# A change to a kernel

A Trainium2 kernel in Tile for eight cores. Each change is traced through the code before it is run; then its result is given, and at the end why.

## The inputs

From the reference program:

~~~python
kernel_name = 'mk_macaron_d1_jaxref_r8_f6351e'
~~~

The reference program's inputs, by name, type and shape, before any split over the cores:

~~~text
L0_attn_x: bfloat16 [32, 256, 128]
L0_attn_W_in: bfloat16 [128, 512]
L0_attn_b_in: bfloat16 [512]
L0_attn_conv_w: bfloat16 [256, 1, 4]
L0_attn_conv_b: bfloat16 [256]
L0_attn_W_xp: bfloat16 [256, 32]
L0_attn_b_xp: bfloat16 [32]
L0_attn_W_dt: bfloat16 [256, 256]
L0_attn_b_dt: bfloat16 [256]
L0_attn_A_log: bfloat16 [256, 16]
L0_attn_D_skip: bfloat16 [256]
L0_attn_W_out: bfloat16 [256, 128]
L0_attn_b_out: bfloat16 [128]
L0_attn_alpha: bfloat16 [128]
L0_attn_beta: bfloat16 [128]
L0_ffn_Wg: bfloat16 [128, 8]
L0_ffn_W1: bfloat16 [8, 128, 176]
L0_ffn_W2: bfloat16 [8, 128, 176]
L0_ffn_W3: bfloat16 [8, 176, 128]
L0_ffn_Ws1: bfloat16 [128, 352]
L0_ffn_Ws2: bfloat16 [128, 352]
L0_ffn_Ws3: bfloat16 [352, 128]
~~~

## The kernel

This version passes the check below. Parts that the changes do not touch are left out, as marked.

~~~python
import contextlib
import itertools
import concourse.bass as bass
from concourse import mybir
AF = mybir.ActivationFunctionType
ALU = mybir.AluOpType
AX = mybir.AxisListType
BF = mybir.dt.bfloat16
F32 = mybir.dt.float32
C = 128
E = 8
H = 176
HS = 352
HE = E * H
HT = HE + HS
NJ = 14
DI = 256
NS = 16
HALF = 512
QTR = 256
GROUPS = [list(range(8))]
ORDER = [11, 12, 13] + list(range(11))
def input_shard_spec():
    return {"L0_attn_x": (("core_a", "core_b", "hbm"), None, None)}
def _pieces():
    out = []
    for j in range(11):
        lo, hi = j * 128, (j + 1) * 128
        es = [e for e in range(E) if e * H < hi and (e + 1) * H > lo]
        out.append([(e, max(lo, e * H), min(hi, (e + 1) * H)) for e in es])
    return out
def _run(*gens):
    live = [[g, n] for g, n in gens]
    while live:
        for it in list(live):
            for _ in range(it[1]):
                try:
                    next(it[0])
                except StopIteration:
                    live.remove(it)
                    break
def kernel(tc, ins, outs):
    nc = tc.nc
    out = outs[0]
    I = {k.replace("L0_attn_", "").replace("L0_ffn_", "f_"): v for k, v in ins.items()}
    pieces = _pieces()
    ctx = contextlib.ExitStack()
    with ctx:
        K = ctx.enter_context(tc.sbuf_pool(name="const", bufs=1))
        W = ctx.enter_context(tc.sbuf_pool(name="work", bufs=2))
        PS = ctx.enter_context(tc.psum_pool(name="ps", bufs=4))
        def bank(tag, bufs):
            return lambda name: PS.tile([128, HALF], F32, name=name, tag=tag, bufs=bufs)
        mmtile, xtile, acctile, smtile = bank("mm", 2), bank("x", 2), bank("acc", 2), bank("sm", 2)
        def urgent(on=True):
            return tc.high_priority() if on else contextlib.nullcontext()
        NOSYNC = mybir.DependencyInfo(mybir.DependencyClass.NoSync, mybir.DependencyReason.DATA)
        def after(later, earlier):
            tc.add_manual_dep(later.ins, earlier.ins.name, NOSYNC, reason="engine order")
        xtm = K.tile([128, 4, 2, C], BF, name="xtm")
# ... lines 61 to 63 left out
        wg = K.tile([128, E], BF, name="wg")
        w1 = K.tile([128, HT], BF, name="w1")
        w2 = K.tile([128, HT], BF, name="w2")
        w3 = K.tile([128, NJ, C], BF, name="w3")
        alog = K.tile([128, 2, NS], BF, name="alog")
# ... lines 69 to 80 left out
        ident = K.tile([128, 128], BF, name="ident")
        identf = K.tile([128, 128], F32, name="identf")
        pexp = K.tile([128, 16], F32, name="pexp")
        ones = K.tile([1, QTR], BF, name="ones")
        wgf = K.tile([128, E], F32, name="wgf")
        warm = K.tile([1, 8], F32, name="warm")
        acol = K.tile([128, 2, NS], F32, name="acol")
# ... lines 88 to 90 left out
        wsrc = K.tile([128, 128], BF, name="wsrc")
        nc.vector.memset(wsrc[:], 0.0)
        def keep_warm(n, src, tile):
            heat = tile("heat")
            for _ in range(n):
                nc.tensor.matmul(heat[:].rearrange("p (r f) -> p r f", r=4), lhsT=src, rhs=src[:, None, :].to_broadcast((128, 4, 128)),
                                 start=True, stop=True)
# ... lines 98 to 104 left out
        ident2 = K.tile([128, 128], BF, name="ident2")
# ... lines 106 to 108 left out
        w2p = K.tile([128, len(bpieces), 128], BF, name="w2p")
# ... lines 110 to 115 left out
        def build_w2p():
            nc.gpsimd.memset(w2p[:], 0.0)
            nc.vector.tensor_copy(wgf[:], wg[:])
            yield
            for i, (j, (e, lo, hi)) in enumerate(bpieces):
                nc.gpsimd.tensor_copy(w2p[:, i, lo - j * 128:hi - j * 128], w2[:, lo:hi])
                if i % 4 == 3:
                    yield
        M = {}
        def mamba_consts():
            win = K.tile([128, 2 * DI], BF, name="win")
            nc.sync.dma_start(out=win[:], in_=I["W_in"][:, :])
            cwT = K.tile([4, DI], BF, name="cwT")
            nc.gpsimd.dma_start(out=cwT[:], in_=I["conv_w"][:, 0, :].rearrange("d k -> k d"))
            bin4 = K.tile([4, DI], BF, name="bin4")
            nc.sync.dma_start(out=bin4[:], in_=I["b_in"][None, 0:DI].to_broadcast((4, DI)))
            rows = K.tile([8, 128], BF, name="rows")
            for r, ap in ((0, I["b_in"][DI:2 * DI]), (2, I["conv_b"][:]), (4, I["b_dt"][:]), (6, I["D_skip"][:])):
                nc.sync.dma_start(out=rows[r:r + 2, :], in_=ap.rearrange("(k p) -> k p", p=128))
            ab = K.tile([128, 2, C], BF, name="ab")
            nc.sync.dma_start(out=ab[:, 0, :], in_=I["alpha"][None, :].to_broadcast((128, C)))
            nc.sync.dma_start(out=ab[:, 1, :], in_=I["beta"][None, :].to_broadcast((128, C)))
            wxp = K.tile([128, 2, 2 * NS], BF, name="wxp")
            nc.sync.dma_start(out=wxp[:], in_=I["W_xp"][:, :].rearrange("(k p) d -> p k d", p=128))
            wdt = K.tile([128, 2, DI], BF, name="wdt")
            nc.sync.dma_start(out=wdt[:], in_=I["W_dt"][:, :].rearrange("(k p) d -> p k d", p=128))
            bxp = K.tile([1, 2 * NS], BF, name="bxp")
            nc.sync.dma_start(out=bxp[:], in_=I["b_xp"][None, :])
            wout = K.tile([128, 2, C], BF, name="wout")
            nc.sync.dma_start(out=wout[:], in_=I["W_out"][:, :].rearrange("(k p) d -> p k d", p=128))
            bout = K.tile([1, C], BF, name="bout")
            nc.sync.dma_start(out=bout[:], in_=I["b_out"][None, :])
            yield
            cmask = K.tile([4, 2, 2, 128], BF, name="cmask")
            nc.gpsimd.memset(cmask[:], 1.0)
            nc.gpsimd.affine_select(out=cmask[:], in_=cmask[:], pattern=[[1, 2], [0, 2], [2, 128]],
                                    compare_op=ALU.is_ge, fill=0.0, base=-3, channel_multiplier=1)
            yield
            cps = smtile("cps")
            nc.tensor.matmul(cps[:, 0:8], lhsT=rows[:, :], rhs=ident[:8, :8], start=True, stop=True)
            cols = K.tile([128, 8], F32, name="cols")
            nc.vector.tensor_copy(cols[:], cps[:, 0:8])
            dD = K.tile([128, 2, 128], BF, name="dD")
            for k in range(2):
                nc.vector.tensor_scalar(dD[:, k, :], ident[:], cols[:, 6 + k:7 + k], None, ALU.mult)
            yield
            wk = K.tile([128, 4, DI], BF, name="wk")
            for k in range(4):
                cwb = smtile("cwb")
                nc.tensor.matmul(cwb[:, :DI], lhsT=ident[:4, k:k + 1].to_broadcast((4, 128)), rhs=cwT[:], start=True, stop=True)
                nc.vector.tensor_tensor(wk[:, k, :], cwb[:, :DI], win[:, :DI], ALU.mult)
                yield
            cwb4 = K.tile([4, DI], BF, name="cwb4")
            after(nc.vector.tensor_tensor(cwb4[:], cwT[:], bin4[:], ALU.mult), M["wt"])
            alf = ab[:, 0, :]
            ca = K.tile([128, 128], BF, name="ca")
            woa = K.tile([128, 2, C], BF, name="woa")
            boa = K.tile([1, C], BF, name="boa")
            wom = K.tile([128, 3], F32, name="wom")
            nc.vector.tensor_reduce(wom[:, 0:2], wout[:], AX.X, ALU.add)
            nc.vector.tensor_reduce(wom[0:1, 2:3], bout[:], AX.X, ALU.add)
            nc.vector.tensor_scalar(wom[:, 0:2], wom[:, 0:2], 1.0 / C, None, ALU.mult)
            nc.vector.tensor_scalar(wom[0:1, 2:3], wom[0:1, 2:3], 1.0 / C, None, ALU.mult)
            for k in range(2):
                nc.vector.scalar_tensor_tensor(woa[:, k, :], wout[:, k, :], wom[:, k:k + 1], alf, ALU.subtract, ALU.mult)
            nc.vector.scalar_tensor_tensor(boa[:], bout[:], wom[0:1, 2:3], alf[0:1], ALU.subtract, ALU.mult)
            nc.vector.scalar_tensor_tensor(ca[:], ident[:], 1.0 / C, alf, ALU.subtract, ALU.mult)
            yield
            M.update(ca=ca, woa=woa, boa=boa, win=win, wk=wk, cwb4=cwb4, cmask=cmask, cols=cols, dD=dD, wxp=wxp, wdt=wdt, bxp=bxp,
                     wout=wout, bout=bout, ab=ab)
            yield
        def token_stats(src, mamba):
            T = len(src)
            bn = W.tile([128, T, 6], F32, name="bn%d" % T)
            mv = W.tile([128, T, 2], F32, name="mv%d" % T)
            for t in range(T):
                nc.vector.bn_stats(out=bn[:, t, :], in_=src[t])
            for t in range(T):
                nc.vector.bn_aggr(out=mv[:, t, :], in_=bn[:, t, :])
            rs = W.tile([128, T], F32, name="rs%d" % T)
            if mamba:
                nc.vector.tensor_scalar(rs[:], mv[:, :, 1], 128.0 / 127.0, None, ALU.mult)
                nc.gpsimd.tensor_tensor(rs[:], rs[:], pexp[:, 8:8 + T], ALU.pow)
            else:
                nc.vector.tensor_scalar(rs[:], mv[:, :, 1], 1e-5, None, ALU.add)
                nc.gpsimd.tensor_tensor(rs[:], rs[:], pexp[:, 0:T], ALU.pow)
            return mv, rs
        def scaled_act(dst, src, mv, rs):
            nm = W.tile([128, 4], F32, name="nm")
            nc.vector.scalar_tensor_tensor(nm[:], mv[:, :, 0], -1.0, rs, ALU.mult, ALU.mult)
            for t in range(len(src)):
                nc.scalar.activation(dst[:, t, :], src[t], AF.Identity, bias=nm[:, t:t + 1], scale=rs[:, t:t + 1])
        def scaled(dst, src, mv, rs):
            for t in range(len(src)):
                nc.vector.tensor_scalar(dst[:, t, :], src[t], mv[:, t, 0:1], rs[:, t:t + 1], ALU.subtract, ALU.mult)
        def ln_ffn(hs, f, act=False):
            if f == 0:
                src = [xtm[:, 2 * h + b, p, :] for h in hs for p in range(2) for b in range(2)]
            else:
                src = [st[h]["x2"][:, t, :] for h in hs for t in range(4)]
            T = len(src)
            tag = {} if T == 4 else dict(tag="aoe", bufs=3)
            xnt = W.tile([128, T, C], F32, name="xnt", **(tag or dict(bufs=1)))
            mv, rs = token_stats(src, False)
            yield
            if T == 8:
                scaled(xnt, src[:4], mv, rs)
                scaled_act(xnt[:, 4:], src[4:], mv[:, 4:], rs[:, 4:])
            else:
                (scaled_act if act else scaled)(xnt, src, mv, rs[:])
            yield
            tag = {} if T == 4 else dict(tag="a2t", bufs=3)
            xnf = W.tile([128, T, C], F32, name="xnf", **(tag or dict(bufs=1)))
            tps = []
            for i, h in enumerate(hs):
                tp = smtile("tp")
                tps.append(tp)
                for t in range(4):
                    nc.tensor.matmul(tp[:, t * 128:(t + 1) * 128], lhsT=xnt[:, 4 * i + t, :], rhs=identf[:],
                                     start=True, stop=True)
            yield
            for i, h in enumerate(hs):
                xn = W.tile([128, HALF], BF, name="xn")
                if act:
                    nc.scalar.activation(xn[:], tps[i][:], AF.Copy)
                else:
# ... lines 242 to 246 left out
        def router(hs, f, xnf):
            T = 4 * len(hs)
# ... lines 249 to 252 left out
            L = W.tile([128, T, E], F32, name="L%d" % T, bufs=1)
            nc.vector.tensor_copy(L[:], lg[:, :T * E].rearrange("p (t e) -> p t e", e=E))
            mx = W.tile([128, T, E], F32, name="mx%d" % T, bufs=1)
            for t in range(T):
                nc.vector.max(mx[:, t, :], L[:, t, :])
            sm = W.tile([128, T, 1], F32, name="sm%d" % T, bufs=1)
            nc.vector.tensor_tensor(sm[:], mx[:, :, 0:1], mx[:, :, 1:2], ALU.add)
            dl = W.tile([128, T, E], F32, name="dl%d" % T, bufs=1)
            nc.vector.scalar_tensor_tensor(dl[:], L[:], 2.0, sm[:].to_broadcast((128, T, E)), ALU.mult, ALU.subtract)
            yield
            th = W.tile([128, T, E], F32, name="th%d" % T, bufs=1)
            nc.scalar.activation(th[:], dl[:], AF.Tanh, scale=0.5)
            mk = W.tile([128, T, E], F32, name="mk%d" % T, bufs=1)
# ... lines 266 to 268 left out
            wt = W.tile([128, T, E], BF, name="wt%d" % T, bufs=1)
            M["wt"] = nc.vector.tensor_tensor(wt[:], th[:], mk[:], ALU.mult)
            yield
            for i, h in enumerate(hs):
# ... lines 273 to 276 left out
                wts = W.tile([E, HALF], BF, name="wts")
                nc.scalar.activation(wts[:], wtp[:E, :], AF.Copy)
                st[h]["f%d" % f]["wts"] = wts
            yield
        def gated(h, f, gate):
            res = st[h]["f%d" % f]
            xn, wts = res["xn"][:], res["wts"]
            xe = W.tile([128, E, HALF], BF, name="xe", tag="b8", bufs=4)
            res["xe"] = xe
            def broadcast(e, pool):
                wb = smtile("wb")
                nc.tensor.matmul(wb[:], lhsT=ident[:E, e:e + 1].to_broadcast((E, 128)), rhs=wts[:], start=True, stop=True)
                if pool:
                    wbs = W.tile([128, HALF], BF, name="wbs", tag="be")
                    nc.scalar.activation(wbs[:], wb[:], AF.Copy)
                    nc.gpsimd.tensor_tensor(xe[:, e, :], wbs[:], xn, ALU.mult)
                else:
                    nc.vector.tensor_tensor(xe[:, e, :], wb[:], xn, ALU.mult)
            if gate == "pe":
                for e in range(E):
                    broadcast(e, e in (3, 5, 7))
                    yield
                return
            wd = nc.dram_tensor("wdram_%d%d" % (f, h), [E, HALF], BF)
            nc.sync.dma_start(out=wd[:, :], in_=wts[:])
            wbc = W.tile([128, E, HALF], BF, name="wbc", tag="b8", bufs=4)
            nc.sync.dma_start(out=wbc[:], in_=wd[None, :, :].to_broadcast((128, E, HALF)))
            yield
            e0 = 0
            if gate == "mix":
                for e in range(2):
                    broadcast(e, False)
                    yield
                e0 = 2
            eng, step = (nc.gpsimd, 1) if gate == "pool" else (nc.vector, 2)
            for e in range(e0, E, step):
                eng.tensor_tensor(xe[:, e:e + step, :], wbc[:, e:e + step, :],
                                  xn[:, None, :].to_broadcast((128, step, HALF)), ALU.mult)
                yield
        st = [dict() for _ in range(2)]
        def ffn(h, f):
            s = st[h]
            res = s["f%d" % f]
            xn = res["xn"][:]
            hid = res.get("hid")
            if hid is None:
                hid = res["hid"] = W.tile([128, NJ, HALF], BF, name="hid", tag="b16", bufs=2)
            o = acctile("fo")
            if f == 0:
                for t, (p, b) in enumerate(((0, 0), (0, 1), (1, 0), (1, 1))):
                    nc.tensor.matmul(o[:, t * 128:(t + 1) * 128], lhsT=ident2[:], rhs=xtm[:, 2 * h + b, p, :],
                                     start=t == 0, stop=False)
            pend = []
            def w3mm(i, j):
                m = 96 if j == 13 else 128
                for t in range(4):
                    nc.tensor.matmul(o[:, t * 128:(t + 1) * 128], lhsT=hid[:m, j, t * 128:(t + 1) * 128],
                                     rhs=w3[:m, j, :], start=f == 1 and i == 0 and t == 0,
                                     stop=i == NJ - 1 and t == 3)
            sils = {}
            def first(i):
                j = ORDER[i]
                m = 96 if j == 13 else 128
                a1 = mmtile("a1")
                nc.tensor.matmul(a1[:m, :], lhsT=w1[:, j * 128:j * 128 + m], rhs=xn, start=True, stop=True)
                sils[j] = W.tile([128, HALF], F32, name="sil", bufs=6)
                st[h]["silu"] = nc.scalar.activation(sils[j][:m, :], a1[:m, :], AF.Silu)
            LEAD = 3
            for i in range(LEAD):
                first(i)
            for i, j in enumerate(ORDER):
                m = 96 if j == 13 else 128
                if i + LEAD < NJ:
                    first(i + LEAD)
                a2 = xtile("a2")
                if j >= 11:
                    nc.tensor.matmul(a2[:m, :], lhsT=w2[:, j * 128:j * 128 + m], rhs=xn, start=True, stop=True)
                else:
                    ps = pieces[j]
                    for n, (e, lo, hi) in enumerate(ps):
                        nc.tensor.matmul(a2[:], lhsT=w2lhs[j, e], rhs=res["xe"][:, e, :],
                                         start=n == 0, stop=n == len(ps) - 1)
                nc.vector.tensor_tensor(hid[:m, j, :], a2[:m, :], sils.pop(j)[:m, :], ALU.mult)
                pend.append((i, j))
                if len(pend) > 3:
                    w3mm(*pend.pop(0))
                yield
            while pend:
                w3mm(*pend.pop(0))
            if f == 0:
                s["x1"] = K.tile([128, 4, C], F32, name="x1_%d" % h)
                nc.scalar.activation(s["x1"][:], o[:].rearrange("q (t c) -> q t c", t=4), AF.Copy,
                                     scale=0.5)
            else:
                ov = o[:].rearrange("q (p b c) -> q p b c", p=2, b=2)
                xv2 = s["x2"][:].rearrange("q (p b) c -> q p b c", p=2)
                for b in range(2):
                    nc.vector.scalar_tensor_tensor(mine[:, h, b], ov[:, :, b], 0.5, xv2[:, :, b], ALU.mult, ALU.add)
            yield
        def mamba_ln(h):
            s = st[h]
            xn2 = K.tile([128, 2, 2, 130], BF, name="xn2_%d" % h)
            nc.gpsimd.memset(xn2[:, :, :, 0:2], 0.0)
            src = [s["x1"][:, t, :] for t in range(4)]
            xt2 = W.tile([128, 4, C], BF, name="xt2")
            x1b = K.tile([128, 4, C], F32, name="x1b_%d" % h)
            s.update(xn2=xn2, xt2=xt2, x1b=x1b)
            mv, rs = token_stats(src, False)
            yield
            scaled(xt2, src, mv, rs)
            yield
            nc.gpsimd.tensor_tensor(x1b[:], s["x1"][:], M["ab"][:, 1:2, :].to_broadcast((128, 4, C)), ALU.add)
            tp = smtile("tp")
            for t in range(4):
                nc.tensor.matmul(tp[:, t * 128:(t + 1) * 128], lhsT=xt2[:, t, :], rhs=ident[:], start=True, stop=True)
            yield
            nc.scalar.activation(xn2[:].rearrange("c p b k -> c (p b) k")[:, :, 2:],
                                 tp[:].rearrange("c (a k) -> c a k", a=4), AF.Copy)
            yield
        def silu_steps(h, names, srcs, col):
            st[h][names] = []
            for k in range(2):
                dst = K.tile([128, HALF], BF, name="%s%d%d" % (names, h, k))
                nc.scalar.activation(dst[:], srcs[k][:], AF.Silu, bias=M["cols"][:, col + k:col + k + 1])
                st[h][names].append(dst)
            yield
        def mamba_conv(h):
            cps = []
            for k in range(2):
                cp = smtile("cp")
                cps.append(cp)
                ks = slice(k * 128, (k + 1) * 128)
                nc.tensor.matmul(cp[:], lhsT=M["cwb4"][:, ks], rhs=M["cmask"][:], start=True, stop=False)
                for p in range(2):
                    for tap in range(4):
                        sh = p - 3 + tap
                        pp, ko = sh % 2, sh // 2
                        nc.tensor.matmul(cp[:, p * 256:(p + 1) * 256], lhsT=M["wk"][:, tap, ks],
                                         rhs=st[h]["xn2"][:, pp, :, 2 + ko:130 + ko],
                                         start=False, stop=p == 1 and tap == 3)
            yield
            yield from silu_steps(h, "xc", cps, 2)
        def mamba_z(h):
            zps = []
            for k in range(2):
                zp = acctile("zp")
                zps.append(zp)
                nc.tensor.matmul(zp[:], lhsT=M["win"][:, DI + k * 128:DI + (k + 1) * 128],
                                 rhs=st[h]["xn2"][:, :, :, 2:130], start=True, stop=True)
            yield
            yield from silu_steps(h, "sz", zps, 0)
        def mamba_bc(h):
            s = st[h]
            xc = s["xc"]
            bt, bc = smtile("bt"), smtile("bc")
            nc.tensor.matmul(bt[:NS, :QTR], lhsT=M["bxp"][:, :NS], rhs=ones[:, :QTR], start=True, stop=False)
            for kk in range(2):
                nc.tensor.matmul(bt[:NS, :QTR], lhsT=M["wxp"][:, kk, :NS], rhs=xc[kk][:, :QTR], start=False, stop=kk == 1)
            for t in range(4):
                o = bc[:, t * 32:(t + 1) * 32]
                nc.tensor.matmul(o, lhsT=ones[:, :128], rhs=M["bxp"][:], start=True, stop=False)
                for kk in range(2):
                    nc.tensor.matmul(o, lhsT=xc[kk][:, t * 128:(t + 1) * 128], rhs=M["wxp"][:, kk, :],
                                     start=False, stop=kk == 1)
            yield
            bts = W.tile([NS, QTR], BF, name="bts")
            nc.vector.tensor_copy(bts[:], bt[:NS, :QTR])
            bd = nc.dram_tensor("bdram%d" % h, [NS, QTR], BF)
            nc.sync.dma_start(out=bd[:, :], in_=bts[:])
            bbc = W.tile([128, NS, QTR], BF, name="bbc", tag="b8", bufs=4)
            nc.sync.dma_start(out=bbc[:], in_=bd[None, :, :].to_broadcast((128, NS, QTR)))
            bcs = W.tile([128, 4, 32], BF, name="bcs")
            nc.vector.tensor_copy(bcs[:], bc[:, :128].rearrange("p (t s) -> p t s", s=32))
            gp = W.tile([128, 2, NS], F32, name="gp")
            nc.vector.tensor_tensor(gp[:], bcs[:, 0:2, 0:NS], bcs[:, 0:2, NS:], ALU.mult)
            g = W.tile([128, 2], F32, name="g")
            nc.vector.tensor_reduce(g[:], gp[:], AX.X, ALU.add)
            s.update(bbc=bbc, bcs=bcs, g=g)
            yield
        def mamba_delta(h):
            s = st[h]
            xc = s["xc"]
            s["D3"], s["u"], s["uT"] = [], [], []
            dps = []
            for k in range(2):
                dp = acctile("dp")
                dps.append(dp)
                for kk in range(2):
                    nc.tensor.matmul(dp[:], lhsT=M["wdt"][:, kk, k * 128:(k + 1) * 128], rhs=xc[kk][:],
                                     start=kk == 0, stop=kk == 1)
            yield
            for k in range(2):
                D3 = W.tile([128, 3, QTR], F32, name="D3", bufs=4)
                sp = nc.scalar.activation(D3[:, 0:2, :], dps[k][:].rearrange("d (p q) -> d p q", p=2), AF.Softplus,
                                          bias=M["cols"][:, 4 + k:5 + k])
                if h == 0:
                    after(sp, st[1]["silu"])
                s["D3"].append(D3)
            yield
            for k in range(2):
                D3 = s["D3"][k]
                u = W.tile([128, HALF], BF, name="u", bufs=4)
                nc.vector.tensor_tensor(u[:], D3[:, 0:2, :].rearrange("d p q -> d (p q)"), xc[k][:], ALU.mult)
                uT = W.tile([128, 4, 128], BF, name="uT", bufs=4)
                nc.sync.dma_start_transpose(out=uT[:], in_=u[:])
                nc.vector.tensor_tensor(D3[:, 2, :], D3[:, 0, :], D3[:, 1, :], ALU.add)
                nc.vector.memset(D3[:].rearrange("d j (b k) -> d j b k", b=2)[:, 0:3:2, :, 0:1], 1e30)
                s["u"].append(u)
                s["uT"].append(uT)
            yield
        def diag_tiles(h):
            s = st[h]
            s["dgB"] = W.tile([128, 2, NS, 128], BF, name="dgB", tag="b8", bufs=4)
            s["dgC"] = W.tile([128, 4, NS, 128], BF, name="dgC", tag="b16", bufs=2)
            s["dgG"] = W.tile([128, 2, 128], BF, name="dgG")
            nc.gpsimd.affine_select(out=s["dgG"][:], in_=s["g"][:, :, None].to_broadcast((128, 2, 128)),
                                    pattern=[[0, 2], [1, 128]], compare_op=ALU.is_equal,
                                    fill=0.0, base=0, channel_multiplier=-1)
            yield from diags(h, "B", 0, 8)
        def diags(h, which, s0, s1):
            s = st[h]
            n = s1 - s0
            o = 0 if which == "B" else NS
            for t in range(2 if which == "B" else 4):
                src = s["bcs"][:, (2 + t) if which == "B" else t, o + s0:o + s1]
                nc.gpsimd.affine_select(out=s["dg" + which][:, t, s0:s1, :],
                                        in_=src[:, :, None].to_broadcast((128, n, 128)),
                                        pattern=[[0, n], [1, 128]], compare_op=ALU.is_equal,
                                        fill=0.0, base=0, channel_multiplier=-1)
            yield
        yzs, ys, dd = {}, {}, {}
        made, moved = {}, {}
        def produce(n, hook=()):
            h, k, q = n // 8, n // 4 % 2, n % 4
            s = st[h]
            if q == 0:
                D3 = s["D3"][k]
                dd[h, k] = xtile("d01"), xtile("d2")
                nc.scalar.activation(dd[h, k][0][:], D3[:, 0:2, :].rearrange("d p q -> d (p q)"), AF.Copy)
            d01, d2 = dd[h, k]
            be = W.tile([128, 4, QTR], BF, name="be")
            nc.gpsimd.tensor_tensor(be[:], s["bbc"][:, q * 4:q * 4 + 4, :],
                                    s["u"][k][:, None, :QTR].to_broadcast((128, 4, QTR)), ALU.mult)
            aoe = W.tile([128, 4, 2, QTR], BF, name="aoe", bufs=3)
            a2 = W.tile([128, 4, QTR], F32, name="a2t", bufs=3)
            for i in range(4):
                sc = acol[:, k, q * 4 + i:q * 4 + i + 1]
                nc.scalar.activation(aoe[:, i, :, :].rearrange("d p q -> d (p q)"), d01[:], AF.Exp, scale=sc)
            for g in hook:
                next(g)
            if q == 0:
                nc.scalar.activation(d2[:, :QTR], D3[:, 2, :], AF.Copy)
            for i in range(4):
                sc = acol[:, k, q * 4 + i:q * 4 + i + 1]
                nc.scalar.activation(a2[:, i, :], d2[:, :QTR], AF.Exp, scale=sc)
            made[n] = [be, aoe, a2]
        def combine_c(n, eng):
            be, aoe, a2 = made[n]
            c = W.tile([128, 4, QTR], BF, name="c", bufs=1)
            eng.tensor_tensor(c[:], aoe[:, :, 1, :], be[:], ALU.mult)
            made[n].append(c)
        def combine(n):
            h, k, q = n // 8, n // 4 % 2, n % 4
            s = st[h]
            c = made[n].pop()
            S = []
            for i in range(0, 4, 2):
                Si = mmtile("S")
                nc.tensor.matmul(Si[:], lhsT=ident[:], rhs=c[:, i:i + 2, :], start=True, stop=False)
                for t in range(2):
                    nc.tensor.matmul(Si[:].rearrange("d (s b k) -> d s b k", s=2, b=2)[:, :, t, :],
                                     lhsT=s["uT"][k][:, 2 + t, :],
                                     rhs=s["dgB"][:, t, q * 4 + i:q * 4 + i + 2, :], start=False, stop=t == 1)
                S.append(Si)
            made[n].append(S)
        def consume(n, hook=()):
            be, aoe, a2, S = made.pop(n)
            hh = W.tile([128, 2 + 4 * QTR], BF, name="hh")
            nc.vector.memset(hh[:, 0:2], 0.0)
            for i in range(0, 4, 2):
                if i:
                    for g in hook:
                        next(g)
                nc.vector.tensor_tensor_scan(hh[:, 1 + i * QTR:1 + (i + 2) * QTR],
                                             a2[:, i:i + 2, :].rearrange("d s q -> d (s q)"), S[i // 2][:], 0.0,
                                             ALU.mult, ALU.add)
            HTt = W.tile([128, 8, 128], BF, name="HTt")
            nc.sync.dma_start_transpose(out=HTt[:], in_=hh[:, 1:1 + 4 * QTR])
            tt = W.tile([128, 4, QTR], BF, name="tt")
            nc.vector.tensor_tensor(tt[:], aoe[:, :, 0, :], hh[:, 0:4 * QTR].rearrange("d (s q) -> d s q", s=4),
                                    ALU.mult)
            TTt = W.tile([128, 8, 128], BF, name="TTt")
            nc.sync.dma_start_transpose(out=TTt[:], in_=tt[:].rearrange("d s q -> d (s q)"))
            moved[n] = HTt, TTt
# ... lines 571 to 589 left out
        def gate_y(h, k):
            s = st[h]
            if k == 0:
                s["yz"] = W.tile([128, 2, HALF], BF, name="yz", bufs=1)
            nc.vector.tensor_tensor(s["yz"][:, k, :], ys[h, k][:], s["sz"][k][:], ALU.mult)
        def slot(n, pre=(), act=(), mid=(), scan=(), end=(), pool_c=False):
            if n in (6, 10, 14, 18):
                m = (n - 6) // 4
                gate_y(m // 2, m % 2)
            for g in pre:
                next(g)
            if pool_c and n + 1 < 16:
                combine_c(n + 1, nc.gpsimd)
            if n + 2 < 16:
                produce(n + 2, act)
            else:
                for g in act:
                    next(g)
            if 0 <= n - 2 < 16:
                project(n - 2)
            if not pool_c and 0 <= n + 1 < 16:
                combine_c(n + 1, nc.vector)
            if 0 <= n + 1 < 16:
                combine(n + 1)
            for g in mid:
                next(g)
            if 0 <= n < 16:
                consume(n, scan)
            for g in end:
                next(g)
        def mamba_post(h):
            s = st[h]
            r, d = smtile("r"), smtile("d")
            for t in range(4):
                ts = slice(t * 128, (t + 1) * 128)
                xt = s["xn2"][:, t // 2, t % 2, 2:130]
                nc.tensor.matmul(r[:, ts], lhsT=xt, rhs=ident[:], start=t == 0, stop=False)
                nc.tensor.matmul(r[:, ts], lhsT=ones[:, :128], rhs=M["bout"][:], start=False, stop=False)
                for k in range(2):
                    nc.tensor.matmul(r[:, ts], lhsT=s["yz"][:, k, ts], rhs=M["wout"][:, k, :], start=False,
                                     stop=k == 1 and t == 3)
            for t in range(4):
                ts = slice(t * 128, (t + 1) * 128)
                xt = s["xn2"][:, t // 2, t % 2, 2:130]
                nc.tensor.matmul(d[:, ts], lhsT=xt, rhs=M["ca"][:], start=t == 0, stop=False)
                nc.tensor.matmul(d[:, ts], lhsT=ones[:, :128], rhs=M["boa"][:], start=False, stop=False)
                for k in range(2):
                    nc.tensor.matmul(d[:, ts], lhsT=s["yz"][:, k, ts], rhs=M["woa"][:, k, :], start=False,
                                     stop=k == 1 and t == 3)
            yield
            mv, rs = token_stats([r[:, t * 128:(t + 1) * 128] for t in range(4)], True)
            yield
            nc.vector.tensor_scalar(rs[:], rs[:], 1e-6, None, ALU.add)
            nc.vector.reciprocal(rs[:], rs[:])
            x2 = s["x1"]
            for t in range(4):
                nc.vector.scalar_tensor_tensor(x2[:, t, :], d[:, t * 128:(t + 1) * 128], rs[:, t:t + 1],
                                               s["x1b"][:, t, :], ALU.mult, ALU.add)
            s["x2"] = x2
            yield
        def iter_slots(a):
            for n in range(a, a + 3):
                slot(n)
                yield
        mine = K.tile([128, 2, 2, 2, C], BF, name="mine")
        def chain(*gs):
            for g in gs:
                yield from g() if callable(g) else g
        def hot(g):
            while True:
                with tc.high_priority():
                    try:
                        next(g)
                    except StopIteration:
                        return
                yield
        def route(hs, f, act=False):
            xnf = None
            for xnf in ln_ffn(hs, f, act):
                yield
            yield from router(hs, f, xnf)
        def steps(g, n):
            for _ in range(n):
                next(g)
        w2g = build_w2p()
        next(w2g)
        f0, f1 = ffn(0, 0), ffn(1, 0)
        r = route([0, 1], 0)
        steps(r, 4)
        steps(r, 2)
        steps(f0, 3)
        _run((r, 1), (w2g, 1))
        g0, g1 = gated(0, 0, "mix"), gated(1, 0, "mix")
        steps(g0, 3)
        steps(f1, 3)
        steps(g1, 3)
        mc = mamba_consts()
        _run((g0, 1), (f0, 1), (mc, 1))
        pre0 = chain(mamba_ln(0), mamba_conv(0), lambda: mamba_bc(0), lambda: mamba_z(0), lambda: mamba_delta(0))
        _run((g1, 1), (f1, 1), (mc, 1), (chain(hot(itertools.islice(pre0, 11)), lambda: diag_tiles(0)), 1))
        ln1, cv1 = mamba_ln(1), mamba_conv(1)
        keep_warm(10, st[1]["f0"]["hid"][:, 10, :128], smtile)
        _run((pre0, 1), (hot(ln1), 1), (diags(0, "B", 8, 16), 1))
        _run((chain(*[diags(0, "C", i, i + 4) for i in (0, 4)]), 1))
        dg = chain(*[diags(0, "C", i, i + 4) for i in (8, 12)], lambda: diag_tiles(1),
                   *[diags(1, w, i, i + n) for w, i, n in (("B", 8, 8), ("C", 0, 4), ("C", 4, 4), ("C", 8, 4), ("C", 12, 4))])
        post = mamba_post(0)
        nxt = route([0], 1, act=True)
        gate = gated(0, 1, "pool")
        with tc.manual_schedule():
            next(cv1)
            produce(0)
            bc1, dl1, z1 = mamba_bc(1), mamba_delta(1), mamba_z(1)
            next(z1)
            next(cv1)
            next(z1)
            next(bc1)
            next(dl1)
            combine_c(0, nc.vector)
            combine(0)
            next(bc1)
            next(dl1)
            produce(1)
            consume(0)
            next(dl1)
            produce(2)
            combine_c(1, nc.vector)
            combine(1)
            slot(1, pre=[dg])
            slot(2, pre=[dg])
            slot(3)
            for n in range(4, 10):
                slot(n, end=[dg])
            slot(10, pre=[post], scan=[post], end=[post, nxt])
            slot(11, act=[nxt], end=[nxt])
            slot(12, act=[nxt, nxt], end=[nxt])
            slot(13, act=[nxt], scan=[nxt], end=[nxt, gate])
            slot(14)
            slot(15, pre=[gate] * 4)
        tail = chain(iter_slots(16), mamba_post(1), lambda: route([1], 1), gated(1, 1, "pe"))
        _run((gate, 1), (ffn(0, 1), 1), (hot(tail), 1))
        every = W.tile([128, 2, 8, HALF], BF, name="every", tag="b16", bufs=2)
        with tc.collective(replica_groups=GROUPS, shared_outs=[every[:]], sems=2) as cc:
            def send(h):
                return cc.remote_dma_broadcast_einops(every[:, h], mine[:, h].rearrange("q b p c -> q (b p c)"),
                                                      remote_sem=cc.sems[h], repeat="R p f -> S p R f")
            def store(h, inc):
                cc.wait_inc(cc.sems[h], inc, acquire=[every[:, h]])
                for b in range(2):
                    eng = (nc.sync, nc.scalar)[b]
                    eng.dma_start(out=out[:, :, :].rearrange("(r x) (k p) c -> x k r (p c)", r=8, p=2)[2 * h + b],
                                  in_=every[:, h].rearrange("q r (b f) -> q b r f", b=2)[:, b])
            inc0 = send(0)
            _run((ffn(1, 1), 1))
            inc1 = send(1)
            store(0, inc0)
            store(1, inc1)
~~~

## The check

Each version is built for the chip and then run in the instruction-level simulator with its race detector on. The run must end, and the outputs must be finite and agree with the reference within bounds. A version can fail by a data race, a semaphore race, a deadlock, NaN or inf, wrong values, a read of memory that it has not written, or a refusal by the build. The simulator fills memory that was never written with NaN and refuses most reads of bytes that still belong to an earlier tile. Tile gives a tile its slot at its first write; tiles of one tag take their slots in the order in which the code first writes them, while other ready work may be reordered; a deadlock over slots is found when the kernel is built. The race detector takes semaphore waits and drains, with what follows from them, as order. Queue order serves between TensorE's matmuls and transposes, except in the row-tile case below; on another engine it does not order a compute instruction's write after an earlier compute instruction's read, whatever the distance. It also counts as data races, when nothing orders them, two engines on one PSUM bank and 32-partition quadrant, reads included; two matmuls from different row tiles of one tiling mode into one bank and quadrant; and two Pool instructions in which different Q7 cores both read or both write the same 16 partitions, the cores being counted from each operand's start partition. A wait on an engine's compute instruction covers its earlier compute instructions. Most reads of SBUF or PSUM bytes last written under another tensor's name are refused, padding included.

## Change 1, to the kernel above

~~~diff
--- before.py
+++ after.py
@@ -155,6 +155,9 @@
             nc.tensor.matmul(cps[:, 0:8], lhsT=rows[:, :], rhs=ident[:8, :8], start=True, stop=True)
             cols = K.tile([128, 8], F32, name="cols")
             nc.vector.tensor_copy(cols[:], cps[:, 0:8])
+            hcols = K.tile([128, 8], F32, name="hcols")
+            nc.vector.tensor_scalar(hcols[:], cols[:], 0.5, None, ALU.mult)
+            M["hcols"] = hcols
             dD = K.tile([128, 2, 128], BF, name="dD")
             for k in range(2):
                 nc.vector.tensor_scalar(dD[:, k, :], ident[:], cols[:, 6 + k:7 + k], None, ALU.mult)
@@ -184,7 +187,7 @@
             M.update(ca=ca, woa=woa, boa=boa, win=win, wk=wk, cwb4=cwb4, cmask=cmask, cols=cols, dD=dD, wxp=wxp, wdt=wdt, bxp=bxp,
                      wout=wout, bout=bout, ab=ab)
             yield
-        def token_stats(src, mamba):
+        def token_stats(src, mamba, res):
             T = len(src)
             bn = W.tile([128, T, 6], F32, name="bn%d" % T)
             mv = W.tile([128, T, 2], F32, name="mv%d" % T)
@@ -195,11 +198,13 @@
             rs = W.tile([128, T], F32, name="rs%d" % T)
             if mamba:
                 nc.vector.tensor_scalar(rs[:], mv[:, :, 1], 128.0 / 127.0, None, ALU.mult)
+                yield
                 nc.gpsimd.tensor_tensor(rs[:], rs[:], pexp[:, 8:8 + T], ALU.pow)
             else:
                 nc.vector.tensor_scalar(rs[:], mv[:, :, 1], 1e-5, None, ALU.add)
+                yield
                 nc.gpsimd.tensor_tensor(rs[:], rs[:], pexp[:, 0:T], ALU.pow)
-            return mv, rs
+            res.extend((mv, rs))
         def scaled_act(dst, src, mv, rs):
             nm = W.tile([128, 4], F32, name="nm")
             nc.vector.scalar_tensor_tensor(nm[:], mv[:, :, 0], -1.0, rs, ALU.mult, ALU.mult)
@@ -216,7 +221,9 @@
             T = len(src)
             tag = {} if T == 4 else dict(tag="aoe", bufs=3)
             xnt = W.tile([128, T, C], F32, name="xnt", **(tag or dict(bufs=1)))
-            mv, rs = token_stats(src, False)
+            mr = []
+            yield from token_stats(src, False, mr)
+            mv, rs = mr
             yield
             if T == 8:
                 scaled(xnt, src[:4], mv, rs)
@@ -294,7 +301,7 @@
                     nc.vector.tensor_tensor(xe[:, e, :], wb[:], xn, ALU.mult)
             if gate == "pe":
                 for e in range(E):
-                    broadcast(e, e in (3, 5, 7))
+                    broadcast(e, e in (1, 3, 5, 7))
                     yield
                 return
             wd = nc.dram_tensor("wdram_%d%d" % (f, h), [E, HALF], BF)
@@ -314,7 +321,10 @@
                                   xn[:, None, :].to_broadcast((128, step, HALF)), ALU.mult)
                 yield
         st = [dict() for _ in range(2)]
-        def ffn(h, f):
+        def leave(h):
+            st[h]["x1"] = K.tile([128, 4, C], F32, name="x1_%d" % h)
+            nc.scalar.activation(st[h]["x1"][:], st[h]["o"][:].rearrange("q (t c) -> q t c", t=4), AF.Copy, scale=0.5)
+        def ffn(h, f, LEAD=3):
             s = st[h]
             res = s["f%d" % f]
             xn = res["xn"][:]
@@ -341,9 +351,10 @@
                 nc.tensor.matmul(a1[:m, :], lhsT=w1[:, j * 128:j * 128 + m], rhs=xn, start=True, stop=True)
                 sils[j] = W.tile([128, HALF], F32, name="sil", bufs=6)
                 st[h]["silu"] = nc.scalar.activation(sils[j][:m, :], a1[:m, :], AF.Silu)
-            LEAD = 3
             for i in range(LEAD):
                 first(i)
+            if f == 1:
+                yield
             for i, j in enumerate(ORDER):
                 m = 96 if j == 13 else 128
                 if i + LEAD < NJ:
@@ -364,15 +375,18 @@
             while pend:
                 w3mm(*pend.pop(0))
             if f == 0:
-                s["x1"] = K.tile([128, 4, C], F32, name="x1_%d" % h)
-                nc.scalar.activation(s["x1"][:], o[:].rearrange("q (t c) -> q t c", t=4), AF.Copy,
-                                     scale=0.5)
+                s["o"] = o
+                if h == 0:
+                    leave(h)
             else:
                 ov = o[:].rearrange("q (p b c) -> q p b c", p=2, b=2)
                 xv2 = s["x2"][:].rearrange("q (p b) c -> q p b c", p=2)
                 for b in range(2):
                     nc.vector.scalar_tensor_tensor(mine[:, h, b], ov[:, :, b], 0.5, xv2[:, :, b], ALU.mult, ALU.add)
             yield
+        def add_beta(h):
+            nc.gpsimd.tensor_tensor(st[h]["x1b"][:], st[h]["x1"][:], M["ab"][:, 1:2, :].to_broadcast((128, 4, C)),
+                                    ALU.add)
         def mamba_ln(h):
             s = st[h]
             xn2 = K.tile([128, 2, 2, 130], BF, name="xn2_%d" % h)
@@ -381,11 +395,14 @@
             xt2 = W.tile([128, 4, C], BF, name="xt2")
             x1b = K.tile([128, 4, C], F32, name="x1b_%d" % h)
             s.update(xn2=xn2, xt2=xt2, x1b=x1b)
-            mv, rs = token_stats(src, False)
+            mr = []
+            yield from token_stats(src, False, mr)
+            mv, rs = mr
             yield
             scaled(xt2, src, mv, rs)
             yield
-            nc.gpsimd.tensor_tensor(x1b[:], s["x1"][:], M["ab"][:, 1:2, :].to_broadcast((128, 4, C)), ALU.add)
+            if h == 0:
+                add_beta(0)
             tp = smtile("tp")
             for t in range(4):
                 nc.tensor.matmul(tp[:, t * 128:(t + 1) * 128], lhsT=xt2[:, t, :], rhs=ident[:], start=True, stop=True)
@@ -395,6 +412,21 @@
             yield
         def silu_steps(h, names, srcs, col):
             st[h][names] = []
+            if h == 1:
+                ths = []
+                for k in range(2):
+                    th = W.tile([128, HALF], F32, name="thx", tag="sil", bufs=6)
+                    nc.scalar.activation(th[:], srcs[k][:], AF.Tanh, bias=M["hcols"][:, col + k:col + k + 1], scale=0.5)
+                    ths.append(th)
+                yield
+                for k in range(2):
+                    dst = K.tile([128, HALF], BF, name="%s%d%d" % (names, h, k))
+                    nc.vector.tensor_scalar(ths[k][:], ths[k][:], 1.0, 0.5, ALU.add, ALU.mult)
+                    nc.vector.scalar_tensor_tensor(dst[:], srcs[k][:], M["cols"][:, col + k:col + k + 1], ths[k][:],
+                                                   ALU.add, ALU.mult)
+                    st[h][names].append(dst)
+                yield
+                return
             for k in range(2):
                 dst = K.tile([128, HALF], BF, name="%s%d%d" % (names, h, k))
                 nc.scalar.activation(dst[:], srcs[k][:], AF.Silu, bias=M["cols"][:, col + k:col + k + 1])
@@ -419,7 +451,7 @@
         def mamba_z(h):
             zps = []
             for k in range(2):
-                zp = acctile("zp")
+                zp = (smtile if h else acctile)("zp")
                 zps.append(zp)
                 nc.tensor.matmul(zp[:], lhsT=M["win"][:, DI + k * 128:DI + (k + 1) * 128],
                                  rhs=st[h]["xn2"][:, :, :, 2:130], start=True, stop=True)
@@ -459,7 +491,7 @@
             s["D3"], s["u"], s["uT"] = [], [], []
             dps = []
             for k in range(2):
-                dp = acctile("dp")
+                dp = (smtile if h else acctile)("dp")
                 dps.append(dp)
                 for kk in range(2):
                     nc.tensor.matmul(dp[:], lhsT=M["wdt"][:, kk, k * 128:(k + 1) * 128], rhs=xc[kk][:],
@@ -620,24 +652,22 @@
         def mamba_post(h):
             s = st[h]
             r, d = smtile("r"), smtile("d")
-            for t in range(4):
-                ts = slice(t * 128, (t + 1) * 128)
-                xt = s["xn2"][:, t // 2, t % 2, 2:130]
-                nc.tensor.matmul(r[:, ts], lhsT=xt, rhs=ident[:], start=t == 0, stop=False)
-                nc.tensor.matmul(r[:, ts], lhsT=ones[:, :128], rhs=M["bout"][:], start=False, stop=False)
-                for k in range(2):
-                    nc.tensor.matmul(r[:, ts], lhsT=s["yz"][:, k, ts], rhs=M["wout"][:, k, :], start=False,
-                                     stop=k == 1 and t == 3)
-            for t in range(4):
-                ts = slice(t * 128, (t + 1) * 128)
-                xt = s["xn2"][:, t // 2, t % 2, 2:130]
-                nc.tensor.matmul(d[:, ts], lhsT=xt, rhs=M["ca"][:], start=t == 0, stop=False)
-                nc.tensor.matmul(d[:, ts], lhsT=ones[:, :128], rhs=M["boa"][:], start=False, stop=False)
-                for k in range(2):
-                    nc.tensor.matmul(d[:, ts], lhsT=s["yz"][:, k, ts], rhs=M["woa"][:, k, :], start=False,
-                                     stop=k == 1 and t == 3)
-            yield
-            mv, rs = token_stats([r[:, t * 128:(t + 1) * 128] for t in range(4)], True)
+            parts = ((r, ident[:], M["bout"], M["wout"]), (d, M["ca"][:], M["boa"], M["woa"]))
+            for o, cen, bias, w in parts:
+                for t in range(4):
+                    ts = slice(t * 128, (t + 1) * 128)
+                    nc.tensor.matmul(o[:, ts], lhsT=s["xn2"][:, t // 2, t % 2, 2:130], rhs=cen, start=t == 0, stop=False)
+                    nc.tensor.matmul(o[:, ts], lhsT=ones[:, :128], rhs=bias[:], start=False, stop=False)
+                    nc.tensor.matmul(o[:, ts], lhsT=s["yz"][:, 0, ts], rhs=w[:, 0, :], start=False, stop=False)
+            yield
+            for o, cen, bias, w in parts:
+                for t in range(4):
+                    ts = slice(t * 128, (t + 1) * 128)
+                    nc.tensor.matmul(o[:, ts], lhsT=s["yz"][:, 1, ts], rhs=w[:, 1, :], start=False, stop=t == 3)
+            yield
+            mr = []
+            yield from token_stats([r[:, t * 128:(t + 1) * 128] for t in range(4)], True, mr)
+            mv, rs = mr
             yield
             nc.vector.tensor_scalar(rs[:], rs[:], 1e-6, None, ALU.add)
             nc.vector.reciprocal(rs[:], rs[:])
@@ -675,7 +705,7 @@
         next(w2g)
         f0, f1 = ffn(0, 0), ffn(1, 0)
         r = route([0, 1], 0)
-        steps(r, 4)
+        steps(r, 5)
         steps(r, 2)
         steps(f0, 3)
         _run((r, 1), (w2g, 1))
@@ -686,48 +716,59 @@
         mc = mamba_consts()
         _run((g0, 1), (f0, 1), (mc, 1))
         pre0 = chain(mamba_ln(0), mamba_conv(0), lambda: mamba_bc(0), lambda: mamba_z(0), lambda: mamba_delta(0))
-        _run((g1, 1), (f1, 1), (mc, 1), (chain(hot(itertools.islice(pre0, 11)), lambda: diag_tiles(0)), 1))
-        ln1, cv1 = mamba_ln(1), mamba_conv(1)
+        _run((g1, 1), (f1, 1), (mc, 1), (chain(hot(itertools.islice(pre0, 12)), lambda: diag_tiles(0)), 1))
         keep_warm(10, st[1]["f0"]["hid"][:, 10, :128], smtile)
-        _run((pre0, 1), (hot(ln1), 1), (diags(0, "B", 8, 16), 1))
-        _run((chain(*[diags(0, "C", i, i + 4) for i in (0, 4)]), 1))
-        dg = chain(*[diags(0, "C", i, i + 4) for i in (8, 12)], lambda: diag_tiles(1),
+        dg = chain(diags(0, "B", 8, 16), *[diags(0, "C", i, i + 4) for i in (0, 4, 8, 12)], lambda: diag_tiles(1),
                    *[diags(1, w, i, i + n) for w, i, n in (("B", 8, 8), ("C", 0, 4), ("C", 4, 4), ("C", 8, 4), ("C", 12, 4))])
-        post = mamba_post(0)
-        nxt = route([0], 1, act=True)
-        gate = gated(0, 1, "pool")
         with tc.manual_schedule():
-            next(cv1)
-            produce(0)
+            next(pre0)
+            leave(1)
+            next(pre0)
+            ln1, cv1 = mamba_ln(1), mamba_conv(1)
+            slot(-2, end=[ln1, ln1, dg])
+            slot(-1, pre=[ln1, ln1], act=[ln1], mid=[cv1], end=[dg])
+            slot(0, act=[cv1], end=[cv1, dg])
             bc1, dl1, z1 = mamba_bc(1), mamba_delta(1), mamba_z(1)
-            next(z1)
-            next(cv1)
-            next(z1)
-            next(bc1)
-            next(dl1)
-            combine_c(0, nc.vector)
-            combine(0)
-            next(bc1)
-            next(dl1)
-            produce(1)
-            consume(0)
-            next(dl1)
-            produce(2)
-            combine_c(1, nc.vector)
-            combine(1)
-            slot(1, pre=[dg])
-            slot(2, pre=[dg])
-            slot(3)
-            for n in range(4, 10):
+            slot(1, mid=[bc1], end=[bc1, dg])
+            slot(2, mid=[dl1], end=[dg])
+            slot(3, act=[dl1], end=[dl1])
+            slot(4, mid=[z1], end=[dg])
+            slot(5, act=[z1], end=[z1, dg])
+            for n in range(6, 9):
                 slot(n, end=[dg])
-            slot(10, pre=[post], scan=[post], end=[post, nxt])
-            slot(11, act=[nxt], end=[nxt])
+            post, nxt = mamba_post(0), route([0], 1, act=True)
+            slot(9, mid=[post], end=[dg])
+            slot(10, pre=[post], scan=[post], end=[post, post, nxt])
+            add_beta(1)
+            slot(11, act=[nxt, nxt], end=[nxt])
             slot(12, act=[nxt, nxt], end=[nxt])
-            slot(13, act=[nxt], scan=[nxt], end=[nxt, gate])
-            slot(14)
-            slot(15, pre=[gate] * 4)
-        tail = chain(iter_slots(16), mamba_post(1), lambda: route([1], 1), gated(1, 1, "pe"))
-        _run((gate, 1), (ffn(0, 1), 1), (hot(tail), 1))
+            slot(13, act=[nxt], scan=[nxt], end=[nxt])
+            gate = gated(0, 1, "pool")
+            F0 = ffn(0, 1)
+            slot(14, pre=[gate], end=[F0, F0])
+            post = mamba_post(1)
+            slot(15, pre=[gate] * 8, end=[F0])
+            slot(16, end=[post, F0])
+            slot(17)
+            gate_y(1, 1)
+            nxt = route([1], 1)
+            steps(post, 1)
+            steps(F0, 1)
+            steps(post, 2)
+            steps(F0, 2)
+            steps(post, 1)
+            steps(nxt, 2)
+            steps(F0, 2)
+            steps(nxt, 2)
+            steps(F0, 2)
+            steps(nxt, 2)
+            steps(F0, 1)
+            steps(nxt, 1)
+            steps(F0, 1)
+            steps(nxt, 2)
+            steps(F0, 1)
+            steps(nxt, 1)
+        _run((F0, 1), (chain(gated(1, 1, "pe")), 1))
         every = W.tile([128, 2, 8, HALF], BF, name="every", tag="b16", bufs=2)
         with tc.collective(replica_groups=GROUPS, shared_outs=[every[:]], sems=2) as cc:
             def send(h):
@@ -740,7 +781,7 @@
                     eng.dma_start(out=out[:, :, :].rearrange("(r x) (k p) c -> x k r (p c)", r=8, p=2)[2 * h + b],
                                   in_=every[:, h].rearrange("q r (b f) -> q b r f", b=2)[:, b])
             inc0 = send(0)
-            _run((ffn(1, 1), 1))
+            _run((ffn(1, 1, 5), 1))
             inc1 = send(1)
             store(0, inc0)
             store(1, inc1)
~~~

### Trace

1. Hunks in order.
 - `hcols` [128,8] F32, half of `cols`, stored in `M`.
 - `token_stats` becomes a generator with one more `yield` before the Pool `pow`; callers use `yield from`.
 - Gate "pe": e=1 joins the ACT/Pool path (`wbs`, tag "be").
 - `leave(h)` takes over the x1 copy out of `fo` (PSUM tag "acc"). `ffn` gets `LEAD` as an argument and, for f==1, a `yield` after the first `a1` tiles (tag "mm").
 - `add_beta` splits off the x1b write; for h=1 it is called later.
 - `silu_steps` for h=1 uses Tanh with `thx` (tag "sil"); `zp` and `dp` for h=1 move to tag "sm".
 - `mamba_post` splits the yz k=0 and k=1 matmuls.
 - Driver: `steps(r, 5)`, `islice(pre0, 12)`, a new `manual_schedule` body, F0 inside it, `ffn(1, 1, 5)`.

2. `hcols` is written on VectorE right after `cols`; `mc` runs to its end before the first Tanh reads it. With y = x+b, th = tanh(0.5x+0.5b), and `(th+1)*0.5` times `(src+cols)` is y·sigmoid(y). `scalar_tensor_tensor` has one PSUM tensor input, as the Trainium skill's PSUM page allows. The arithmetic holds.

3. Are the route steps counted right? The old code called `nxt` 1+2+3+3 = 9 times before `gate` read `wts`. The new code calls it 1+3+3+3 = 10 times, one more for the `yield` in `token_stats`. For h=1: 2+2+2+1+2+1 = 10. Parts of `ln_ffn` and `router` are left out, but the difference of one matches the added `yield`.

4. Counts of the other generators.
 - mamba_ln: 5; ln1 uses 2+2+1.
 - cv1: 3, at slot -1 mid, slot 0 act, slot 0 end. bc1: 2. dl1: 3. z1: 3.
 - post: 5; for h=0 at slot 9 mid, slot 10 pre, scan, end, end.
 - dg: 11 entries (1+4+1+5), used at slots -2,-1,0,1,2,4,5,6,7,8,9.
 - gate: 9 yields, used 1+8.
 - F0: 16 yields; 4 in slots, 10 after, 2 in the last `_run`.
 No `next` runs past an end.

5. Data order of the diagonals: C pieces 0, 4, 8, 12 come at the ends of slots -1, 0, 1, 2; `project(0)` runs in slot 2 (its body is left out), `project(3)` in slot 5. B 8..16 of h=0 is written in slot -2 and read by `combine(2)` in slot 1. For h=1, B is complete at slot 5, and `combine(8)` is in slot 7. Written before read.

6. `mamba_post` accumulation: each of `r` and `d` has its own bank, and `start=t == 0` comes once, on the first matmul of the bank. The later `stop=False` columns find clear bits and overwrite, and the k=1 pass adds. `gate_y(0,1)` at slot 10 precedes `pre=[post]`; `gate_y(1,1)` precedes `steps(post, 1)`. The split is sound. `add_beta(1)` writes x1b_1 before post(1) reads it and before x1 is overwritten.

7. Tag "sm" (2 slots) under the manual order up to slot 10: tp, then cp×2 (freed by VectorE at slot 0 end), bt/bc (slot 1), dp×2 (slots 2 and 3), zp×2 (slots 4 and 5), r/d (9 and 10). Each pair is freed before the next is first written on TensorE. Tag "sil": with LEAD=5, at most 6 are live against `bufs=6`. Both fit.

8. Tag "acc" (2 slots) near `leave(1)`. fo1 now stays until after the Softplus step, `next(pre0)` then `leave(1)`. Does zp/dp of h=0 starve? zp0 takes fo0's slot, zp1 takes it after Silu(zp0), dp0 after Silu(zp1), dp1 after Softplus(dp0). The last of these lies inside `manual_schedule`, while dp1's matmuls are traced before it. If work traced earlier may still be placed among the manual instructions, this resolves through one slot. If the block demands all earlier work first, it is a cycle. The printed lines do not decide that.

9. Tag "mm" (2 slots). What does the manual block allow? In the passing code, slot n calls `combine(n+1)`, two S tiles, before `consume(n)`, whose scans free the two S tiles of n. So TensorE can stand waiting while VectorE goes on: the fixed order is per engine, not global.
 Middle trip, slot 4: VectorE runs combine_c(5), then scan(4). TensorE writes S(5) as scan(4) frees S(4). VectorE needs nothing behind that wait, because every `mid` step (cv1, bc1, dl1, z1, post) issues only matmuls. Closed for those slots.

10. Last trips, slot 14: `slot(14, pre=[gate], end=[F0, F0])`. n+1 = 15 < 16, so `combine(15)` writes S(15), two tiles. They take both "mm" slots once scan(14) has freed S(14). S(15) is read only by `consume(15)`, which is in slot 15.
 Then F0's first step runs `first(0..2)`: `a1 = mmtile("a1")` and a matmul. Both "mm" slots hold S(15), so this first write waits for scan(15). Code order within the tag puts S(15) first, so a1 cannot go ahead of it.
 F0's second step, still in slot 14, runs i=0, j=11: `nc.vector.tensor_tensor(hid[:m, j, :], a2[:m, :], sils.pop(j)[:m, :], ALU.mult)`. `sils[11]` is written by the Silu that reads the first a1.

11. Could something free a slot earlier? Between that multiply and scan(15), VectorE has `hh` memset and scans in `consume(15)`, all later in code order than slot 14's `end`. No other reader of S(15) exists; `made[n].append(S)` goes to `consume` alone. a2's own tag "x" is free after `produce(15)` in slot 13, so it does not help or hurt.
 The cycle is: a1's matmul waits for scan(15); scan(15) stands behind the hid multiply on VectorE; the multiply waits for Silu; Silu waits for a1. In the old driver F0 ran in `_run` outside the manual block, where the scheduler could move scan(15) ahead.

12. Would the first F0 step alone be harmless? Yes: TensorE and ACT would wait, and scan(15) would pass on VectorE. It is the second `F0` in `end=[F0, F0]` that puts a VectorE instruction in front. Slot 15's F0 comes after `consume(15)`, so that one is free of the fault.

13. Tags "b16" and "b8": dgC1 follows hid1 and keep_warm; F0's hid takes dgC0's slot; wbc and xe of gate take those of bbc0 and dgB0, all released before slot 14. `fo` of F0 is first written at i=3, after `gate_y(1,1)`. No second fault there.

14. Weighing: arithmetic, step counts and write-before-read hold. The "mm" slot cycle in slot 14 follows from two buffers and VectorE's code order in the manual block; the "acc" case of step 8 would have the same kind of outcome. The remaining doubt is whether the block really keeps VectorE in code order. The forecast is a slot deadlock found at the build.

Verdict before the run: it deadlocks (chance of passing: 15 in 100).

### Result

The version deadlocked.

~~~text
concourse.bass_interp.DeadlockException: Deadlock detected!
Tile a1_1850 (needed by I-1851, InstMatmult from kernel.py::351) is waiting for a slot of tag 'mm' of pool 'ps' (bufs=2); all of that tag's slots are held by S_1830, S_1834.
If the tiles on a line above must be live at the same time, raise bufs= for their tag or give some of them another tag.
Core 0, ins I-1853, InstActivation from kernel.py::353 deadlocked waiting for instruction I-1851, InstMatmult from kernel.py::351 to complete in instruction I-1853
Core 0, ins I-1855, InstMatmult from kernel.py::351 deadlocked waiting for instruction I-1851, InstMatmult from kernel.py::351 to start in instruction I-1855
Core 0, ins I-1857, InstActivation from kernel.py::353 deadlocked waiting for instruction I-1855, InstMatmult from kernel.py::351 to complete in instruction I-1857
Core 0, ins I-1857, InstActivation from kernel.py::353 deadlocked waiting for instruction I-1853, InstActivation from kernel.py::353 to start in instruction I-1857
Core 0, ins I-1859, InstMatmult from kernel.py::351 deadlocked waiting for instruction I-1855, InstMatmult from kernel.py::351 to start in instruction I-1859
Core 0, ins I-1861, InstActivation from kernel.py::353 deadlocked waiting for instruction I-1857, InstActivation from kernel.py::353 to start in instruction I-1861
Core 0, ins I-1863, InstMatmult from kernel.py::351 deadlocked waiting for instruction I-185
~~~

## Trying a fix

Steps 10 to 12 found it: a1_1850, needed by I-1851 at kernel.py::351, is F0's first tile in slot 14; S_1830 and S_1834 are S(15), held until scan(15). Both F0 steps belong after consume(15). The message is cut off.

~~~diff
--- before.py
+++ after.py
@@ -746,7 +746,7 @@
             gate = gated(0, 1, "pool")
             F0 = ffn(0, 1)
-            slot(14, pre=[gate], end=[F0, F0])
+            slot(14, pre=[gate])
             post = mamba_post(1)
-            slot(15, pre=[gate] * 8, end=[F0])
+            slot(15, pre=[gate] * 8, end=[F0, F0, F0])
             slot(16, end=[post, F0])
             slot(17)
~~~

Both scans of S(15) now precede the first a1 write and the first hid multiply in code order, so the mm cycle is gone. After slot 15 F0 has still made three steps, so its 16 yields, the sil count of at most six and the first write of fo are unchanged. The message names no acc tile, which speaks against step 8's doubt. Left-out lines of project, and a later race or slot wait that the deadlock hid, remain the risk. Chance of passing: 77 in 100.

The patched version passed the check.

The run confirms that the slot cycle is gone and that no further fault shows in the check; the patched version was not run on a chip. The patch cures the fault. It gives up only the place of two F0 steps inside slot 14. By step 12 the first could likely have stayed, so "Both F0 steps belong after consume(15)" is a choice for that step, which no run tested alone.

## Why change 1 failed

The deciding rule comes from the check's text and the message: a tile gets its slot at its first write, in code order within its tag, and here the read that frees the slot stood behind a VectorE instruction that needs the new tile. The code supplies the fixed VectorE order, under `tc.manual_schedule()`. In the first kernel `ffn(0, 1)` ran only after `slot(15)`, so the scans of `consume(15)` were already ahead.

On a chip. The build stops while the instructions are being ordered, so no program exists and nothing reaches a chip.

The trace in hindsight. Steps 10 and 11 decided it and reached the real cause. One clause in step 11 is false: "where the scheduler could move scan(15) ahead". In the first kernel `slot(15)`, with `consume(15)`, stands before `_run((gate, 1), (ffn(0, 1), 1), (hot(tail), 1))`, so the scan was already ahead. The recounted step totals hold: nxt 10, dg 11, gate 9, post 5, F0 16 as 4+10+2.

Step 8 left open whether `leave(1)` and tag "acc" form a cycle, and step 14 then expected "the same kind of outcome". The patched version keeps those lines and passes, which settles it for the check. Step 12, a single F0 in slot 14, was not run and crosses `project(13)`, whose body is left out.

To carry over. When steps of a generator move inside a manually ordered block, list for each tag who holds its slots at that point, and check that the releasing read does not stand, in its engine's fixed order, behind an instruction that needs, directly or through other engines, the tile that is waiting for the slot.
